# A change to a kernel

A Trainium2 kernel in raw Bass. Each change is traced through the code before it is run; then its result is given, and at the end why.

## The inputs

The reference program's inputs, by name, type and shape:

~~~text
x: float32 [3125, 256]
src: int32 [50000]
dst: int32 [50000]
L0_gnn_W1_l: float32 [256, 256]
L0_gnn_W1_r: float32 [256, 256]
L0_gnn_b1: float32 [256]
L0_gnn_W2_l: float32 [256, 256]
L0_gnn_W2_r: float32 [256, 256]
L0_gnn_b2: float32 [256]
L0_ffn_router_w: float32 [8, 256]
L0_ffn_w1: float32 [8, 256, 256]
L0_ffn_b1: float32 [8, 256]
L0_ffn_w2: float32 [8, 256, 256]
L0_ffn_b2: float32 [8, 256]
~~~

## The kernel

This version passes the check below. Parts that the changes do not touch are left out, as marked.

~~~python
from contextlib import ExitStack
import concourse.bass as bass
from concourse import mybir
F32 = mybir.dt.float32
F16 = mybir.dt.float16
I32 = mybir.dt.int32
U32 = mybir.dt.uint32
ALU = mybir.AluOpType
ACT = mybir.ActivationFunctionType
AX = mybir.AxisListType
RMAX = bass.bass_isa.ReduceOp.max
P = 128
EPS = 1e-5
EXPONENT_AT = 23
def build(nc, x, src, dst, w1l, w1r, b1, w2l, w2r, b2, router_w, ew1, eb1, ew2, eb2, out):
    N, D = x.shape
    E = src.shape[0]
    KD = D // P
    NT = -(-N // P)
    LAST = N - (NT - 1) * P
# ... lines 21 to 23 left out
    HALF = 2
    OF_BANK = 4
    NW = NT * P // WD
    NGROUP = NW // GW
    WPP = P
# ... lines 29 to 34 left out
    LN_PARTS = ((0, 2), (2, 6), (6, 12), (12, 18), (18, NT))
# ... lines 36 to 44 left out
    NE = router_w.shape[0]
    TOPK = 2
    BATCH = 4
    FIRST_OF = (0, 4, 8, 12, 16, 20, 23)
    NB = len(FIRST_OF)
    IN_BATCH = [b - a for a, b in zip(FIRST_OF, FIRST_OF[1:] + (NT,))]
# ... lines 51 to 57 stand in the diff
    MIN_ROUNDS = -(-TOPK * N // (PAIR * UNITS))
    MAX_ROUNDS = -(-MAX_PAIRS // UNITS)
    NTAB = UNITS * MAX_ROUNDS + 4
    MID_BATCH = 3
    XW = D + 8
    COEF, CHOSEN, NODE_ID = D, D + TOPK, D + 2 * TOPK
# ... lines 64 to 66 left out
    with ExitStack() as ctx:
        def sb(name, shape, dt):
            return ctx.enter_context(nc.sbuf_tensor(name, shape, dt))
        def sem(name):
            return ctx.enter_context(nc.semaphore(name))
        bank = [ctx.enter_context(nc.psum_tensor(f"bank{i}", [P, 512], F32)) for i in range(4, 8)]
        counts_ps = ctx.enter_context(nc.psum_tensor("counts_ps", [P, 4, 512], F32))
# ... lines 74 to 76 left out
        xs_dram = nc.dram_tensor("xs_dram", (NE * REGION + PAIR + TOPK * P, XW), F32, kind="Internal").ap()
        adj = sb("adj", [P, NT, AC], F16)
        y = sb("y", [P, NT, 2 * D], F16)
        w = sb("w", [P, KD, 2 * D], F32)
        biases = sb("biases", [P, 2 * D], F32)
        b1b, b2b = biases[:, 0:D], biases[:, D:2 * D]
        ident = sb("ident", [P, P], F32)
# ... lines 84 to 183 left out
        tok = ([w_flat[:, k * XW:(k + 1) * XW] for k in range(2 * KD - 1)] + [lo_t[:, 0:2 * XW].bitcast(F32)]
               + [later([XW], F32) for _ in range(KEPT - 2 * KD)])
        pad_t = biases[:, 0:XW]
        meta = key_t[:, 2 * NTAB:2 * NTAB + 2 * NB * BATCH * (XW - D)].bitcast(F32).rearrange("p (t c) -> p t c", c=XW - D)
# ... lines 188 to 190 left out
        rw_t = later([KD, NE], F32)
# ... lines 192 to 195 left out
        mix = later([BATCH, NE], U32)
        less = later([BATCH, NE], F32)
        ex = later([BATCH, NE], F32)
        pick = later([BATCH, TOPK], F32)
        mask = later([BATCH * TOPK, NE], F32)
        both = later_h([BATCH, NE])
        pairs_of = later_h([BATCH, NE])
        before = later_h([BATCH + 1, NE])
        esum = later([BATCH], F32)
        resum = later([BATCH], F32)
        prob = later([BATCH, TOPK], F32)
        base_e = later([NE], F32)
        pos = later([BATCH, NE], F32)
        posm = later([BATCH * TOPK, NE], F32)
        slot_f = later([BATCH * TOPK], F32)
        slots = later([NB * BATCH * TOPK], U32)
        node = later([NB * BATCH], F32)
        spare = later([TOPK], F32)
# ... lines 214 to 216 left out
        b1_t = later([KD, NE], F32)
        end_i = later([NE], I32)
        assert oh_used[0] <= 2 * GW * (P + KEYS)
        FREE_TILES = 2 * KD * D // P
        ew2_sb, eb2_sb = (adj[:, n * NE:(n + 1) * NE, 0:2 * KD * D].bitcast(F32) for n in range(2))
        ew1_sb = adj[:, 2 * NE:3 * NE, 0:2 * KD * D].bitcast(F32)
        assert 3 * NE <= NT and KD == 2
        def ew(of, e, k):
            return of[:, bass.ds(e, 1), k * D:(k + 1) * D].rearrange("p a n -> p (a n)")
        moe_used = [2 * KD * D]
        def expert(shape, dt):
            n = 2
            for d in shape:
                n *= d
            if moe_used[0] % AC == 0:
                moe_used[0] += 2 * KD * D
            if moe_used[0] // AC != (moe_used[0] + n - 1) // AC:
# ... lines 234 to 254 stand in the diff
        iota_j = key_t[:, 0:2 * NTAB].bitcast(I32)
        jf = expert([NTAB], F32)
        bound = expert([2 * NE], F32)
        weight = expert([2 * NE], F32)
        skip = expert([NE], F32)
        past = expert([2 * NE, NTAB], F32)
        landed = expert([2 * NE, NTAB], F32)
        skipped = expert([NE, NTAB], F32)
        tab_e = expert([NTAB], F32)
        tab_w = expert([NTAB], F32)
        tab_row = expert([NTAB], F32)
        tab_ef = expert([NTAB], F32)
        tab_ei = expert([NTAB], I32)
        tab_wi = expert([NTAB], I32)
        tab_ri = expert([NTAB], I32)
        nround_i = expert([2], I32)
        names = ["edges_in", "x_in", "w_in", "consts", "iota", "first_ge", "firsts", "chunk_ix", "start_ix",
# ... lines 272 to 277 left out
                 "held", "pool_held", "pool_step", "z1_in", "table", "ends", "padded", "zeros", "meta_in",
                 "ew_in", "b1_in", "xe_tr", "xe_t_in", "hid", "ge_in", "ye_ps", "ye_in",
                 "ysum_in", "rdeg_in", "w1_in"]
        S = {n: sem(n) for n in names}
        for n in ("next_in", "wl_in", "wr_in", "w2_in", "b_in", "var1_in", "rstd1_in", "rel_in"):
            S[n] = sem(n)
        x1_in = [sem(f"x1_in{c}") for c in range(len(X_PARTS))]
        z_out = [sem(f"z_out{q}") for q in range(2)]
        DIRECT = 2
        CHUNKS = ((0, 5), (5, 10), (10, 15), (15, 20), (20, NT - DIRECT))
        NQ = len(CHUNKS)
        y2_in = [sem(f"y2_in{c}") for c in range(NQ)]
        chain = sem("dve_chain")
# ... lines 291 to 297 stand in the diff
        runs_dst = dst[0:E].rearrange("(p c) -> p c", c=RUN)
        chunks = dst.rearrange("(p c) -> p c", c=CHUNK)
        runs_of_dst = dst.rearrange("(p c) -> p c", c=RUN)
        nrm_of = (nrm[:, :], xt[:, :])
        nrm_t_of = (nrm_t[:, :], zi[:, :])
        z_of = (zt[:, :], yo[:, :].bitcast(F32))
        out_of = (bank[1], bank[3])
        turned_of = (bank[0], bank[2])
        sizes = [(hi - lo) * WPP for lo, hi in PARTS]
        key_at = (counts_ps[0:RUN, 0, 0:sizes[0]], counts_ps[0:RUN, 3, 0:sizes[1]])
        lo_at = (counts_ps[0:RUN, 1, 0:sizes[0]], counts_ps[0:RUN, 3, sizes[1]:2 * sizes[1]])
        rel_at = (counts_ps[0:RUN, 2, 0:sizes[0]], counts_ps[0:RUN, 2, 0:sizes[1]])
        def tile_rows(ap, t):
            return ap[bass.ds(t * P, P), :]
        def all_z1(engine):
            for q in range(2):
                engine.wait_ge(z_out[q], 16 * len(range(q, NT, 2)))
        def groups_of(t):
            return range(NEED[t + LEAD - 1], NEED[t + LEAD]) if t + LEAD < NT else range(0)
        def pad_experts(engine, of):
            engine.wait_ge(S["ends"], 1)
# ... lines 319 to 327 stand in the diff
                lo, hi = X_PARTS[c]
                sp.dma_start(yx[:, lo:hi, :], x[lo * P:hi * P, :].rearrange("(t p) n -> p t n", p=P)
                             ).then_inc(x1_in[c], 16)
            def weights(to, of, done):
# ... lines 332 to 339 left out
            for b, v in ((b1b, b1), (b2b, b2)):
                sp.dma_start(b[:, :], v.rearrange("(a n) -> a n", a=1).to_broadcast((P, D))).then_inc(S["b_in"], 16)
# ... lines 342 to 344 left out
            sp.dma_start(yx[0:LAST, NT - 1, :], x[(NT - 1) * P:N, :]).then_inc(x1_in[-1], 16)
# ... lines 346 to 349 left out
            with sp.If(sp.value_load(flag_i[0:1, 0:1], min_val=0, max_val=1) == 1):
# ... lines 351 to 387 left out
            with sp.Fori(0, NE) as e:
                node_tile(e + FREE_TILES)
                sp.wait_ge(S["agg"], NT + FREE_TILES)
                sp.dma_start(ew2_sb[:, bass.ds(e, 1), :].rearrange("p a (k n) -> p (a k) n", n=D),
                             ew2[bass.ds(e, 1), :, :].rearrange("a (k p) n -> p (a k) n", p=P)
                             ).then_inc(S["ew_in"], 16)
                sp.dma_start(ew1_sb[:, bass.ds(e, 1), :].rearrange("p a (k n) -> p (a k) n", n=D),
                             ew1[bass.ds(e, 1), :, :].rearrange("a (k p) n -> p (a k) n", p=P)
                             ).then_inc(S["ew_in"], 16)
                sp.dma_start(ew(eb2_sb, e, 0), eb2[bass.ds(e, 1), :].to_broadcast((P, D))).then_inc(S["ew_in"], 16)
# ... lines 398 to 401 left out
            sp.dma_start(xt[0:LAST, :], x[(NT - 1) * P:N, :]).then_inc(S["x_in"], 16)
            sp.wait_ge(S["u_ready"], NT - 1)
            sp.dma_start(out[(NT - 2) * P:(NT - 1) * P, :], uo).then_inc(S["u_out"], 16)
            sp.wait_ge(S["u_ready"], NT)
# ... lines 406 to 440 stand in the diff
            g = nc.gpsimd
            g.iota(wstart, [[WD, NW]], base=0, channel_multiplier=0).then_inc(S["iota"], 1)
            g.iota(wlo_i, [[WD * WPP, NG]], base=-1, channel_multiplier=WD).then_inc(S["iota"], 1)
            g.iota(iota_4[:, :, :], [[1, P], [0, HALF]], base=1, channel_multiplier=0,
                   allow_small_or_imprecise_dtypes=True).then_inc(S["iota"], 1)
            pool.wait_ge(S["consts"], 1)
            g.affine_select(out=ident[:, :], in_=ident[:, :], compare_op=ALU.not_equal, fill=1.0, base=0,
                            pattern=[[-1, P]], channel_multiplier=1).then_inc(S["iota"], 1)
            def root_of(c):
                at = slice(*LN_PARTS[c])
                pool.wait_ge(S["var1_in"], c + 1)
                g.tensor_tensor(ln_scale[:, at], veps[:, at], minus_half[:, at], ALU.pow).then_inc(S["pool_step"], 1)
                pool.wait_ge(S["pool_step"], c + 1)
                g.tensor_tensor(ln_bias[:, at], ln_scale[:, at], nmean[:, at], ALU.mult).then_inc(S["rstd1_in"], 1)
            def run_gathers(part):
                pool.wait_ge(S["start_ix"], part + 1)
                for k in range(*PARTS[part]):
                    for r, v in ((run_d, runs_dst), (run_s, runs_src)):
                        g.indirect_dma_start(r[:, k, :], None, v,
                                             bass.IndirectOffsetOnAxis(ap=start_u[:, k:k + 1], axis=1)
# ... lines 461 to 464 left out
            for part, (lo, hi) in enumerate(PARTS):
                for k in range(lo, hi):
                    g.indirect_dma_start(crow[:, k, :], None, runs_of_dst,
                                         bass.IndirectOffsetOnAxis(ap=row_u[:, k:k + 1], axis=0)
# ... lines 469 to 478 left out
            g.iota(iota_j, [[1, NTAB]], base=0, channel_multiplier=0).then_inc(S["iota"], 1)
# ... lines 480 to 482 left out
            g.iota(spare, [[P, TOPK]], base=NE * REGION + PAIR, channel_multiplier=1,
                   allow_small_or_imprecise_dtypes=True).then_inc(S["iota"], 1)
            pool.wait_ge(S["iota"], 8)
            g.affine_select(out=spare, in_=spare, compare_op=ALU.is_ge, fill=0.0, base=-LAST,
                            pattern=[[0, TOPK]], channel_multiplier=1).then_inc(S["iota"], 1)
            g.iota(meta[:, :, NODE_ID - D:NODE_ID - D + 1], [[P, NB * BATCH], [0, 1]], base=0, channel_multiplier=1,
# ... lines 489 to 494 left out
            def scatter(t, j):
                pool.wait_ge(S["slots"], j + 1)
                pool.sem_inc(S["pool_held"], 1)
                for k in range(TOPK):
                    g.indirect_dma_start(xs_dram, bass.IndirectOffsetOnAxis(
                        ap=slots[:, t * TOPK + k:t * TOPK + k + 1], axis=0),
                        tok[t % KEPT], None).then_inc(scattered[t % 2], 16)
                if t > 0:
                    pool.wait_ge(scattered[(t - 1) % 2], ((t - 1) // 2 + 1) * (16 * TOPK))
# ... lines 504 to 512 stand in the diff
                if t == NT - 1:
                    scatter(*to_scatter[t - BATCH - 1])
                    scatter(*to_scatter[t - BATCH])
                root(t)
# ... lines 517 to 520 left out
            pool.wait_ge(S["table"], 1)
            pool.wait_ge(S["u_out"], 16 * NT)
            rounds = pool.value_load(nround_i[0:1, 0:1], min_val=MIN_ROUNDS, max_val=MAX_ROUNDS)
            with pool.Fori(0, rounds) as n:
                for u in range(UNITS):
# ... lines 526 to 538 stand in the diff
            group_onehots_now(group, slot)
        def group_onehots_now(group, slot):
            for oh, n, of in ((oh_src, P, lo_t), (oh_key, KEYS, key_t)):
                last = nc.vector.tensor_tensor(
                    oh[0:RUN, slot, :].rearrange("p (g k w) -> p g k w", k=n, w=HALF),
                    iota_4[0:RUN, 0:n, :].rearrange("p (g k) w -> p g k w", g=1).to_broadcast((RUN, GW // HALF, n, HALF)),
                    of[0:RUN, bass.ds(group * GW, GW)].rearrange("p (g a w) -> p g a w", a=1, w=HALF
                                                                 ).to_broadcast((RUN, GW // HALF, n, HALF)), ALU.is_equal)
            last.then_inc(S["onehot"], 1)
        def group_counts(pe, group, slot):
            pe.wait_ge(S["onehot"], group + 1)
            for g in range(GW // HALF):
                stat_g = oh_src[0:RUN, slot, g * HALF * P:(g + 1) * HALF * P].rearrange("p (k w) -> p k w", w=HALF)
                mov_g = oh_key[0:RUN, slot, g * HALF * KEYS:(g + 1) * HALF * KEYS].rearrange("p (k w) -> p k w", w=HALF)
                for h in range(HALF):
                    bank_of, at = divmod(g * HALF + h, OF_BANK)
                    last = nc.tensor.matmul(counts_ps[:, 2 * slot + bank_of, at * P:at * P + KEYS],
# ... lines 556 to 558 left out
        def group_keep(act, group, at):
            act.wait_ge(S["counted"], group + 1)
            nc.scalar.activation(
                adj[:, :, bass.ds(at, GW * WD)].rearrange("p b (h d) -> p b h d", d=WD),
                counts_ps[:, 2 * (group % 2):2 * (group % 2) + 2, :].rearrange("p g (w c) -> p (g w) c", w=OF_BANK)
                [:, :, 0:KEYS].rearrange("p h (b d) -> p b h d", d=WD),
                ACT.Copy).then_inc(S["adj_in"], 1)
        @block.vector
        def _(dve):
# ... lines 568 to 574 left out
            v.memset(ident[:, :], 0.0).then_inc(S["consts"], 1)
# ... lines 576 to 588 left out
            def stats(c, begun=0):
# ... lines 590 to 594 left out
                v.tensor_scalar(nmean[:, lo:hi], mv[:, lo:hi, 0:1].rearrange("p t a -> p (t a)"), -1.0, None, ALU.mult)
                v.tensor_scalar(veps[:, lo:hi], mv[:, lo:hi, 1:2].rearrange("p t a -> p (t a)"), EPS, None, ALU.add
                                ).then_inc(S["var1_in"], 1)
            def split_y(t, out_, scale, bias=None, root_to=zt[:, :], of=bank[1]):
                dve.wait_ge(S["hi_in"], t + 1)
                last = v.scalar_tensor_tensor(out_[0], of[:, 0:D], scale, out_[1], ALU.mult, ALU.subtract)
# ... lines 601 to 641 left out
            def keys(part):
# ... lines 643 to 646 left out
                v.tensor_tensor(key1[:, g_], key_f[:, g_], valid[:, g_], ALU.mult).then_inc(S["keys"], 1)
                v.scalar_tensor_tensor(flag[0:WPP, 2 + lo:2 + hi], rel[:, g_, RUN - 1:RUN].rearrange("p g a -> p (g a)"),
                                       float(WD), not_end[:, g_], ALU.is_le, ALU.mult).then_inc(S["flag_in"], 1)
            def turned_keys(part):
                lo, hi = PARTS[part]
                m, at = (hi - lo) * WPP, lo * WPP
# ... lines 653 to 665 left out
            v.tensor_reduce(scl[:, 0:1], counts_ps[:, 0, 0:D], AX.X, ALU.max).then_inc(S["wsum"], 1)
# ... lines 667 to 722 left out
            v.tensor_tensor(deg_eq, rel_t.rearrange("p (w a) -> p w a", a=1).to_broadcast((RUN, NW, WD)),
                            iota_4[0:RUN, 0:WD, 0:1].rearrange("p d a -> p a d").to_broadcast((RUN, NW, WD)),
                            ALU.is_equal).then_inc(S["deg_eq"], 1)
# ... lines 726 to 738 left out
            with dve.If(dve.value_load(flag_i[0:1, 0:1], min_val=0, max_val=1) == 1):
                n = [0]
                def then(ins, at=0):
                    n[0] += 1
                    ins.then_inc(S["all_keys"], 1)
                    dve.wait_ge(S["all_keys"], at + n[0])
# ... lines 745 to 757 left out
                with dve.Fori(0, NW) as wi:
                    at, links = wi * 5, n[0]
# ... lines 760 to 767 left out
                    dve.sem_inc(S["held"], 1)
# ... lines 769 to 783 left out
            dve.sem_inc(S["rdeg_in"], 1)
# ... lines 785 to 834 left out
            dve.sem_inc(S["sums_free"], 1)
            def x2_and_norm(t):
# ... lines 837 to 852 left out
                dve.sem_inc(S["held"], 1)
# ... lines 854 to 865 left out
            def choose(j):
# ... lines 867 to 870 left out
                dve.sem_inc(S["held"], 1)
# ... lines 872 to 898 left out
                v.tensor_tensor(meta[:, FIRST_OF[j]:FIRST_OF[j] + BATCH, COEF - D:CHOSEN - D], prob, each(resum, TOPK), ALU.mult)
            def place(j):
                dve.wait_ge(S["prefix"], j + 1)
                link(v.tensor_tensor(pos, bank[3][:, 0:BATCH * NE].rearrange("p (t e) -> p t e", e=NE),
                                     base_e.rearrange("p (a e) -> p a e", a=1).to_broadcast((P, BATCH, NE)), ALU.add))
                last = v.tensor_tensor(base_e, base_e, bank[3][:, BATCH * NE:(BATCH + 1) * NE], ALU.add)
# ... lines 905 to 907 left out
                for k in range(TOPK):
                    last = v.tensor_tensor(posm.rearrange("p (t k) e -> p t k e", k=TOPK)[:, :, k, :],
                                           mask.rearrange("p (t k) e -> p t k e", k=TOPK)[:, :, k, :], pos, ALU.mult)
                link(last)
                for q in range(IN_BATCH[j]):
                    t = FIRST_OF[j] + q
                    v.tensor_copy(tok[t % KEPT][:, D:XW], meta[:, t:t + 1, :].rearrange("p t c -> p (t c)"))
                link(v.tensor_reduce(slot_f, posm, AX.X, ALU.add))
                if j == NB - 1:
                    at = (IN_BATCH[j] - 1) * TOPK
                    link(v.scalar_tensor_tensor(slot_f[:, at:at + TOPK], slot_f[:, at:at + TOPK], node[:, LAST_AT:LAST_AT + 1],
                                                spare, ALU.mult, ALU.add))
                v.tensor_copy(slots[:, FIRST_OF[j] * TOPK:(FIRST_OF[j] + BATCH) * TOPK], slot_f).then_inc(S["slots"], 1)
            for t in range(NT):
# ... lines 922 to 927 left out
                if t % BATCH == 1 and 0 < j < NB - 1:
                    place(j - 1)
                    if j == MID_BATCH:
                        link(v.scalar_tensor_tensor(mid_f[:, 0, :], iota_e, -float(REGION), base_e, ALU.mult, ALU.add))
                        v.tensor_copy(mid_i[:, 0, :], mid_f[:, 0, :])
                        link(v.tensor_scalar(mid_i[:, 1, :], mid_f[:, 0, :], float(PAIR - 1), None, ALU.add))
                        link(v.tensor_scalar(mid_i, mid_i, PAIR.bit_length() - 1, None, ALU.logical_shift_right))
# ... lines 935 to 940 left out
            link(v.scalar_tensor_tensor(cnt, iota_e, -float(REGION), base_e, ALU.mult, ALU.add))
            link(v.tensor_scalar(nt_i, cnt, float(PAIR - 1), None, ALU.add))
            link(v.tensor_scalar(nt_i, nt_i, PAIR.bit_length() - 1, None, ALU.logical_shift_right))
# ... lines 944 to 954 left out
            v.tensor_scalar(skip, cum[0], -1.0, REGION / PAIR, ALU.mult, ALU.add)
            link(v.tensor_scalar(nround_i[:, 1:2], total, float(UNITS - 1), None, ALU.add))
            def over(a, n):
                return a.rearrange("p (e a) -> p e a", a=1).to_broadcast((P, n, NTAB))
            link(v.tensor_tensor(past, jf.rearrange("p (a j) -> p a j", a=1).to_broadcast((P, 2 * NE, NTAB)),
                                 over(bound, 2 * NE), ALU.is_ge))
            v.tensor_reduce(tab_e, past[:, 0:NE, :].rearrange("p e j -> p j e"), AX.X, ALU.add)
            link(v.tensor_tensor(skipped, past[:, 0:NE, :], over(skip, NE), ALU.mult))
            v.tensor_reduce(tab_row, skipped.rearrange("p e j -> p j e"), AX.X, ALU.add)
            link(v.tensor_tensor(landed, past, over(weight, 2 * NE), ALU.mult))
            v.tensor_scalar(tab_ef, tab_e, float(NE - 1), None, ALU.min)
            link(v.tensor_reduce(tab_w, landed.rearrange("p e j -> p j e"), AX.X, ALU.add))
            link(v.tensor_tensor(tab_row, tab_row, jf, ALU.add))
            v.tensor_scalar(tab_ri, tab_row, float(PAIR), float(NE * REGION), ALU.mult, ALU.min)
            v.tensor_copy(tab_ei, tab_ef)
            v.tensor_copy(tab_wi, tab_w)
            v.tensor_scalar(nround_i[:, 0:1], nround_i[:, 1:2], UNITS.bit_length() - 1, None, ALU.logical_shift_right).then_inc(S["table"], 1)
# ... lines 972 to 1012 stand in the diff
            pe.wait_ge(S["consts"], 2)
            def norms(q):
                for k in range(KD):
                    last = te.matmul(counts_ps[:, q, 0:D], ones, wsq[q][:, k, :], start=(k == 0), stop=(k == KD - 1))
                return last
            def turn(t):
# ... lines 1019 to 1021 left out
                for k in range(KD):
                    last = te.transpose(turned_of[t % 2][:, k * P:(k + 1) * P],
                                        nrm_of[t % 2][:, k * P:(k + 1) * P], ident[:, :])
                last.then_inc(S["nrm_tr"], 1)
            def project_x(t):
# ... lines 1027 to 1030 left out
                for k in range(KD):
                    last = te.matmul(out_of[t % 2][:, :], nrm_t_of[t % 2][:, k * P:(k + 1) * P], w[:, k, :],
                                     start=(k == 0), stop=(k == KD - 1))
                last.then_inc(S["projected"], 1)
            def turn_keys(part):
# ... lines 1036 to 1039 left out
                for to, a in ((rel_at[part], rel), (key_at[part], key1), (lo_at[part], lo1)):
                    for k in range(lo, hi):
                        last = te.transpose(to[:, (k - lo) * WPP:(k - lo + 1) * WPP], a[:, k, :], ident[:, :])
                last.then_inc(S["keys_tr"], 1)
            def first_chunks():
                pe.wait_ge(S["first_ge"], 1)
                for k in range(NG):
                    for j in range(FIRSTS):
                        last = te.matmul(counts_ps[0:WPP, 3, k:k + 1], below[:, j, k * WPP:(k + 1) * WPP],
                                         one_h[0:NCH, :], start=(j == 0), stop=(j == FIRSTS - 1))
                last.then_inc(S["firsts"], 1)
            def degrees():
# ... lines 1052 to 1054 left out
                for t in range(NT):
                    last = te.matmul(bank[2][:, DEG_AT + t:DEG_AT + t + 1], deg_flat[:, t * P:(t + 1) * P], one_h[0:RUN, :],
# ... lines 1057 to 1135 left out
            with pe.If(pe.value_load(flag_i[0:1, 0:1], min_val=0, max_val=1) == 1):
                pe.wait_ge(S["adj_in"], FIRST_GROUPS)
                pe.sem_inc(S["all_counted"], 2)
                with pe.Fori(0, NW) as wi:
# ... lines 1140 to 1142 left out
                    with pe.Fori(0, STEPS // 2) as i:
                        for q in range(2):
                            pe.wait_ge(S["all_onehot"], wi * STEPS + i * 2 + (q + 1))
                            for c in range(STEP):
                                last = te.matmul(counts_ps[:, 0, 0:KEYS], all_src[:, q, c, :],
                                                 all_key[:, q, c, :], start=False, stop=False)
                            last.then_inc(S["all_counted"], 1)
                    te.matmul(counts_ps[:, 0, 0:KEYS], zero_h, all_iota[:, 0:KEYS], start=False, stop=True
                              ).then_inc(S["all_window"], 1)
                pe.wait_ge(S["all_kept"], NW + 1)
                with pe.Fori(0, NT) as t:
                    for b in range(NT):
                        last = te.matmul(bank[2][:, bass.ds(t + DEG_AT, 1)], adj[:, b, bass.ds(t * P, P)], one_h[:, :],
# ... lines 1156 to 1163 left out
            phase2(NT - 1, freed=[hi - 1 for _, hi in CHUNKS])
# ... lines 1165 to 1168 left out
            def turn_token(t):
                pe.wait_ge(S["normed"], t + 1 + NT)
                pe.wait_ge(S["nrm_t_in"], t + 2 * NT)
                for c in range(KD):
                    last = te.transpose(bank[0][:, c * P:(c + 1) * P], tok[t % KEPT][:, c * P:(c + 1) * P], ident[:, :])
                last.then_inc(S["nrm_tr"], 1)
            def score(t):
# ... lines 1176 to 1180 left out
                for c in range(KD):
                    last = te.matmul(bank[1][:, q * NE:(q + 1) * NE], nrm_t[:, c * P:(c + 1) * P], rw_t[:, c, :],
                                     start=(c == 0), stop=(c == KD - 1))
                last.then_inc(S["logits"], 1)
            def prefix(j):
                pe.wait_ge(S["masks"], j + 1)
                te.matmul(bank[3][:, 0:BATCH * NE], tri, both.rearrange("p t e -> p (t e)"), start=True, stop=False)
                te.matmul(bank[3][:, 0:BATCH * NE], ones_h, before[:, 0:BATCH, :].rearrange("p t e -> p (t e)"),
                          start=False, stop=True)
                te.matmul(bank[3][:, BATCH * NE:(BATCH + 1) * NE], ones_h,
                          before[:, BATCH:, :].rearrange("p t e -> p (t e)"), start=True, stop=True
                          ).then_inc(S["prefix"], 1)
            def first_reads(b):
                for c, (lo, _) in enumerate(CHUNKS):
# ... lines 1195 to 1198 left out
            aggregate(0, counts_ps[:, 2, :], {4: [turn_last_hidden], 9: [lambda: project(2 * NT - 1)]}, first_reads)
            pe.wait_ge(S["rw_in"], 16 * KD)
            pe.wait_ge(S["iota"], 11)
            for t in range(1, NT):
# ... lines 1203 to 1210 left out
                if t == NT - 1:
                    between[16] = [lambda: turn_token(t - 1)]
                    between[NT - 3] = [lambda: score(t - 1)]
                    between[NT - 1] = [lambda: prefix(NB - 2)]
                aggregate(t, counts_ps[:, (t + 2) % SUMS, :], between)
# ... lines 1216 to 1227 stand in the diff
                pe.wait_ge(S["xe_t_in"], i + 1)
                for m in range(KD):
                    for k in range(KD):
                        last = te.matmul(hid_ps[s][:, m * PAIR:(m + 1) * PAIR], w1_of[s][:, k, m * P:(m + 1) * P],
                                         xe_t[s][:, k * PAIR:(k + 1) * PAIR], start=(k == 0), stop=(k == KD - 1))
                last.then_inc(S["hid"], 1)
            def result(i, s):
# ... lines 1235 to 1252 stand in the diff
                for u in range(UNITS):
# ... lines 1254 to 1260 stand in the diff
            def square(q, of, done):
                act.wait_ge(S[done], 16)
                a.activation(wsq[q], of, ACT.Square).then_inc(S["wsq"], 1)
            def norm_x(t):
# ... lines 1265 to 1268 left out
                a.activation(nrm_of[t % 2], yx[:, t, :], ACT.Identity, bias=ln_bias[:, t:t + 1], scale=ln_scale[:, t:t + 1]
                             ).then_inc(S["normed"], 1)
            def turn_x(t):
# ... lines 1272 to 1274 left out
                a.activation(nrm_t_of[t % 2], turned_of[t % 2][:, 0:D], ACT.Copy).then_inc(S["nrm_t_in"], 1)
            def turn(t, func):
                act.wait_ge(S["nrm_tr"], t + 1)
                act.wait_ge(S["projected"], t)
                a.activation(nrm_t[:, :], bank[0][:, 0:D], func).then_inc(S["nrm_t_in"], 1)
            def high(t, to, scale, of=bank[1]):
                act.wait_ge(S["projected"], t + 1)
                a.activation(to, of[:, 0:D], ACT.Copy, scale=scale).then_inc(S["hi_in"], 1)
            def outputs(t):
# ... lines 1284 to 1286 left out
                a.activation(z_of[t % 2], out_of[t % 2][:, D:2 * D], ACT.Copy).then_inc(S["z1_in"], 1)
                high(t, y[:, t, D:2 * D], scl_i[:, 8:9].bitcast(F32), out_of[t % 2])
            def turned_rel(part):
# ... lines 1290 to 1292 left out
                a.activation(rel_t[:, lo * WPP:lo * WPP + m], rel_at[part], ACT.Copy).then_inc(S["rel_in"], 1)
# ... lines 1294 to 1327 left out
            flagged = act.value_load(flag_i[0:1, 0:1], min_val=0, max_val=1)
            with act.If(flagged == 1):
                act.sem_inc(S["all_kept"], 1)
                with act.Fori(0, NW) as wi:
                    act.wait_ge(S["all_window"], wi + 1)
                    a.activation(adj[:, :, bass.ds(wi * WD, WD)],
                                 counts_ps[:, 0, 0:KEYS].rearrange("p (b d) -> p b d", d=WD), ACT.Copy
                                 ).then_inc(S["all_kept"], 1)
                act.wait_ge(S["all_kept"], NW + 1)
                act.sem_inc(S["all_done"], 1)
# ... lines 1338 to 1345 left out
            for t in range(NT):
# ... lines 1347 to 1355 left out
                if t == NT - DIRECT:
                    act.wait_ge(S["counted"], NGROUP)
                    for k in range(KD):
                        act.dma_start(rw_t[:, k, :], router_w[:, k * P:(k + 1) * P].rearrange("e p -> p e")
                                      ).then_inc(S["rw_in"], 16)
                    for k in range(KD):
# ... lines 1362 to 1372 left out
            def phase3(t):
                act.wait_ge(S["nrm_tr"], t + 1 + 2 * NT)
                a.activation(nrm_t[:, :], bank[0][:, 0:D], ACT.Copy).then_inc(S["nrm_t_in"], 1)
# ... lines 1376 to 1385 left out
            rounds = act.value_load(nround_i[0:1, 0:1], min_val=MIN_ROUNDS, max_val=MAX_ROUNDS)
            a.activation(scl[:, 14:15], scl[:, 8:9], ACT.Gelu)
            act.wait_ge(S["b1_in"], 16 * KD)
            def turn_rows(i, s):
                act.wait_ge(S["xe_tr"], i + 1)
                a.activation(xe_t[s], xt_ps[s], ACT.Copy).then_inc(S["xe_t_in"], 1)
            def gelu(i, s):
                e = act.value_load(tab_ei[0:1, bass.ds(i, 1)], min_val=0, max_val=NE - 1)
                act.wait_ge(S["hid"], i + 1)
                for m in range(KD):
                    last = a.activation(ge_t[s][:, m * PAIR:(m + 1) * PAIR], hid_ps[s][:, m * PAIR:(m + 1) * PAIR], ACT.Gelu,
# ... lines 1397 to 1420 stand in the diff
    import numpy as _np
    import concourse.bacc as _bacc
    from concourse import mybir as _mybir
    from concourse.bass_utils import run_bass_kernel_spmd as _run
# ... lines 1425 to 1435 left out
~~~

## The check

Each version is built for the chip and then run in the instruction-level simulator with its race detector on. The run must end, and the outputs must be finite and agree with the reference within bounds. A version can fail by a data race, a semaphore race, a deadlock, NaN or inf, wrong values, a read of memory that it has not written, or a refusal by the build. The simulator fills memory that was never written with NaN and refuses most reads of bytes that still belong to an earlier tile.

## Change 1, to the kernel above

~~~diff
--- before.py
+++ after.py
@@ -51,7 +51,7 @@
     KEPT = 2 * BATCH
     LAST_AT = (NB - 1) * BATCH + IN_BATCH[-1] - 1
     SUMS = 4
-    PAIR = 2 * P
+    PAIR = P
     REGION = N + PAIR + (-(N + PAIR)) % 16
     MAX_PAIRS = (TOPK * N) // PAIR + NE
     UNITS = 4
@@ -234,21 +234,19 @@
                 moe_used[0] = (moe_used[0] // AC + 1) * AC + 2 * KD * D
             assert moe_used[0] % AC + n <= AC
             return later(shape, dt, adj_flat, moe_used)
-        def halves(a):
-            return a.rearrange("p (h n) -> p h n", h=2)
-        xe = [halves(expert([2 * XW], F32)) for _ in range(2)]
+        xe = [expert([XW], F32) for _ in range(UNITS)]
         w1_of = [expert([KD, D], F32) for _ in range(2)]
         xe_t = [expert([KD * PAIR], F32) for _ in range(2)]
         ge_t = [expert([KD * PAIR], F32) for _ in range(2)]
-        ysum = [halves(expert([2 * D], F32)) for _ in range(2)]
-        ye = [halves(expert([2 * D], F32)) for _ in range(UNITS)]
-        xt_ps = [counts_ps[:, s, :] for s in range(2)]
-        hid_ps = [counts_ps[:, 2 + s, :] for s in range(2)]
-        y_ps = [halves(bank[2 + s][:, :]) for s in range(2)]
-        ids = [expert([2], U32) for _ in range(UNITS)]
-        match = [[expert([TOPK], F32) for _ in range(2)] for _ in range(2)]
-        tab_c = expert([2 * NTAB], F32)
-        tab_id = expert([2 * NTAB], F32)
+        ysum = [expert([D], F32) for _ in range(2)]
+        ye = [expert([D], F32) for _ in range(UNITS)]
+        xt_ps = [counts_ps[:, s, 0:KD * PAIR] for s in range(2)]
+        hid_ps = [counts_ps[:, 2 + s, 0:KD * PAIR] for s in range(2)]
+        y_ps = [bank[2 + s][:, 0:D] for s in range(2)]
+        ids = [expert([1], U32) for _ in range(UNITS)]
+        match = [expert([TOPK], F32) for _ in range(UNITS)]
+        tab_c = expert([NTAB], F32)
+        tab_id = expert([NTAB], F32)
         cnt = expert([NE], F32)
         nt_i = expert([NE], I32)
         cum = [expert([NE], F32) for _ in range(4)]
@@ -291,7 +289,7 @@
         chunk_in = [sem(f"chunk_in{q}") for q in range(2)]
         run_in = [sem(f"run_in{q}") for q in range(2)]
         scattered = [sem(f"scattered{q}") for q in range(2)]
-        xe_in = [sem(f"xe_in{s}") for s in range(2)]
+        xe_in = [sem(f"xe_in{u}") for u in range(UNITS)]
         ye_out = [sem(f"ye_out{u}") for u in range(UNITS)]
         block = ctx.enter_context(nc.Block())
         runs_src = src[0:E].rearrange("(p c) -> p c", c=RUN)
@@ -319,9 +317,7 @@
             engine.wait_ge(S["zeros"], 1)
             for e in of:
                 end = engine.value_load(end_i[0:1, e:e + 1], min_val=e * REGION, max_val=e * REGION + N)
-                engine.dma_start(xs_dram[bass.ds(end, PAIR), :].rearrange("(h p) n -> p h n", p=P),
-                                 pad_t.rearrange("p (h n) -> p h n", h=1).to_broadcast((P, 2, XW))
-                                 ).then_inc(S["padded"], 16)
+                engine.dma_start(xs_dram[bass.ds(end, PAIR), :], pad_t).then_inc(S["padded"], 16)
         @block.sync
         def _(sp):
             def x_part(c):
@@ -406,35 +402,30 @@
             sp.dma_start(out[(NT - 1) * P:, :], uo[0:LAST, :]).then_inc(S["u_out"], 16)
             pad_experts(sp, range(0, NE // 2))
             for u in range(UNITS):
-                sp.wait_ge(ye_out[u], 32)
+                sp.wait_ge(ye_out[u], 16)
             sp.wait_ge(S["table"], 1)
             def row_of(i):
                 return sp.value_load(tab_ri[0:1, bass.ds(i, 1)], min_val=0, max_val=NE * REGION)
-            def load_rows(row, s):
-                sp.dma_start(xe[s], xs_dram[bass.ds(row, PAIR), :].rearrange("(h p) n -> p h n", p=P)
-                             ).then_inc(xe_in[s], 16)
+            def load_rows(row, u):
+                sp.dma_start(xe[u], xs_dram[bass.ds(row, PAIR), :]).then_inc(xe_in[u], 16)
             first_row = row_of(0)
             sp.wait_ge(S["padded"], 16 * NE)
             for q in range(2):
                 sp.wait_ge(scattered[q], 16 * TOPK * len(range(q, NT, 2)))
             load_rows(first_row, 0)
-            load_rows(row_of(1), 1)
-            third_row = row_of(2)
-            sp.wait_ge(S["xe_tr"], 1)
-            sp.wait_ge(S["meta_in"], 1)
-            load_rows(third_row, 0)
+            for u in range(1, UNITS):
+                load_rows(row_of(u), u)
             rounds = sp.value_load(nround_i[0:1, 0:1], min_val=MIN_ROUNDS, max_val=MAX_ROUNDS)
             with sp.Fori(0, rounds) as n:
                 for u in range(UNITS):
-                    i, s = n * UNITS + u, u % 2
-                    row = row_of(i + 3)
-                    sp.wait_ge(S["xe_tr"], n * UNITS + (u + 2))
+                    row = row_of(n * UNITS + (u + UNITS))
+                    sp.wait_ge(S["xe_tr"], n * UNITS + (u + 1))
                     sp.sem_inc(S["held"], 1)
-                    sp.wait_ge(S["meta_in"], n * UNITS + (u + 2))
+                    sp.wait_ge(S["meta_in"], n * UNITS + (u + 1))
                     sp.sem_inc(S["held"], 1)
-                    load_rows(row, 1 - s)
+                    load_rows(row, u)
             for u in range(UNITS):
-                sp.wait_ge(ye_out[u], rounds * 32 + 32)
+                sp.wait_ge(ye_out[u], rounds * 16 + 16)
                 sp.sem_inc(S["held"], 1)
         @block.gpsimd
         def _(pool):
@@ -504,9 +495,8 @@
                     pool.sem_inc(S["tok_free"], 1)
             pool.wait_ge(S["zeros"], 1)
             for u in range(UNITS):
-                for h in range(2):
-                    at = NE * REGION + (2 * u + h) * (PAIR // 8)
-                    pool.dma_start(xs_dram[at:at + PAIR // 8, :], pad_t[0:PAIR // 8, :]).then_inc(ye_out[u], 16)
+                at = NE * REGION + u * (PAIR // UNITS)
+                pool.dma_start(xs_dram[at:at + PAIR // UNITS, :], pad_t[0:PAIR // UNITS, :]).then_inc(ye_out[u], 16)
             pool.sem_inc(S["tok_free"], KEPT)
             to_scatter = [(t0 + q, j) for j, t0 in enumerate(FIRST_OF) for q in range(IN_BATCH[j])]
             for t in range(NT):
@@ -526,13 +516,12 @@
                     i = n * UNITS + u
                     before_it = pool.value_load(tab_wi[0:1, bass.ds(i, 1)], min_val=0, max_val=MAX_PAIRS)
                     for q in range(UNITS):
-                        pool.wait_ge(ye_out[q], (before_it + (UNITS - 1 - q)) // UNITS * 32 + 32)
-                    for h in range(2):
-                        pool.wait_ge(S["ye_in"], n * (2 * UNITS) + (2 * u + h + 5))
-                        pool.sem_inc(S["pool_held"], 1)
-                        g.indirect_dma_start(out, bass.IndirectOffsetOnAxis(ap=ids[u][:, h:h + 1], axis=0), ye[u][:, h, :],
-                                             None, bounds_check=N - 1, oob_is_err=False, compute_op=ALU.add
-                                             ).then_inc(ye_out[u], 16)
+                        pool.wait_ge(ye_out[q], (before_it + (UNITS - 1 - q)) // UNITS * 16 + 16)
+                    pool.wait_ge(S["ye_in"], n * UNITS + (u + 3))
+                    pool.sem_inc(S["pool_held"], 1)
+                    g.indirect_dma_start(out, bass.IndirectOffsetOnAxis(ap=ids[u], axis=0), ye[u],
+                                         None, bounds_check=N - 1, oob_is_err=False, compute_op=ALU.add
+                                         ).then_inc(ye_out[u], 16)
         def group_onehots(dve, group, slot):
             if group >= 2:
                 dve.wait_ge(S["counted"], group - 1)
@@ -972,41 +961,39 @@
             dve.wait_ge(S["ew_in"], 16 * 3 * NE)
             dve.wait_ge(S["table"], 1)
             rounds = dve.value_load(nround_i[0:1, 0:1], min_val=MIN_ROUNDS, max_val=MAX_ROUNDS)
-            def keep_meta(i, s, arrived):
-                dve.wait_ge(xe_in[s], arrived)
-                v.tensor_copy(halves(tab_id[:, bass.ds(i * 2, 2)]), xe[s][:, :, NODE_ID:NODE_ID + 1])
-                for h in range(2):
-                    last = v.scalar_tensor_tensor(match[s][h], xe[s][:, h, CHOSEN:NODE_ID], tab_ef[:, bass.ds(i, 1)],
-                                                  xe[s][:, h, COEF:CHOSEN], ALU.is_equal, ALU.mult,
-                                                  accum_out=tab_c[:, bass.ds(i * 2 + h, 1)])
-                last.then_inc(S["meta_in"], 1)
+            def keep_meta(i, u, arrived):
+                dve.wait_ge(xe_in[u], arrived)
+                v.tensor_copy(tab_id[:, bass.ds(i, 1)], xe[u][:, NODE_ID:NODE_ID + 1])
+                v.scalar_tensor_tensor(match[u], xe[u][:, CHOSEN:NODE_ID], tab_ef[:, bass.ds(i, 1)],
+                                       xe[u][:, COEF:CHOSEN], ALU.is_equal, ALU.mult,
+                                       accum_out=tab_c[:, bass.ds(i, 1)]).then_inc(S["meta_in"], 1)
+            def keep_w1(i, s):
+                e = dve.value_load(tab_ei[0:1, bass.ds(i, 1)], min_val=0, max_val=NE - 1)
+                v.tensor_copy(w1_of[s].rearrange("p k n -> p (k n)"),
+                              ew1_sb[:, bass.ds(e, 1), :].rearrange("p a n -> p (a n)")).then_inc(S["w1_in"], 1)
             def result(i, n, u):
                 s = u % 2
                 e = dve.value_load(tab_ei[0:1, bass.ds(i, 1)], min_val=0, max_val=NE - 1)
                 dve.wait_ge(S["meta_in"], n * UNITS + (u + 1))
-                dve.wait_ge(ye_out[u], n * 32 + 32)
+                dve.wait_ge(ye_out[u], n * 16 + 16)
                 dve.sem_inc(S["held"], 1)
-                v.tensor_copy(ids[u], tab_id[:, bass.ds(i * 2, 2)])
-                dve.wait_ge(S["ye_in"], n * (2 * UNITS) + (2 * u + 2))
+                v.tensor_copy(ids[u], tab_id[:, bass.ds(i, 1)])
+                dve.wait_ge(S["ye_in"], n * UNITS + (u + 1))
                 dve.wait_ge(S["ye_ps"], n * UNITS + (u + 1))
-                v.tensor_tensor(ysum[s], y_ps[s], ew(eb2_sb, e, 0).rearrange("p (h n) -> p h n", h=1)
-                                .to_broadcast((P, 2, D)), ALU.add).then_inc(S["ysum_in"], 1)
-            def keep_w1(i, s):
-                e = dve.value_load(tab_ei[0:1, bass.ds(i, 1)], min_val=0, max_val=NE - 1)
-                v.tensor_copy(w1_of[s].rearrange("p k n -> p (k n)"),
-                              ew1_sb[:, bass.ds(e, 1), :].rearrange("p a n -> p (a n)")).then_inc(S["w1_in"], 1)
+                v.tensor_tensor(ysum[s], y_ps[s], ew(eb2_sb, e, 0), ALU.add).then_inc(S["ysum_in"], 1)
             keep_w1(0, 0)
             keep_w1(1, 1)
             keep_meta(0, 0, 16)
             keep_meta(1, 1, 16)
             dve.wait_ge(S["hid"], 1)
             keep_w1(2, 0)
-            keep_meta(2, 0, 32)
+            keep_meta(2, 2, 16)
+            keep_meta(3, 3, 16)
             with dve.Fori(0, rounds) as n:
                 for u in range(UNITS):
                     result(n * UNITS + u, n, u)
                     keep_w1(n * UNITS + (u + 3), 1 - u % 2)
-                    keep_meta(n * UNITS + (u + 3), 1 - u % 2, n * 32 + 16 * ((u + 3) // 2 + 1))
+                    keep_meta(n * UNITS + (u + UNITS), u, n * 16 + 32)
         @block.tensor
         def _(pe):
             te = nc.tensor
@@ -1216,12 +1203,10 @@
             turn_token(NT - 1)
             score(NT - 1)
             prefix(NB - 1)
-            def turn_rows(s, arrived):
-                pe.wait_ge(xe_in[s], arrived)
-                for h in range(2):
-                    for k in range(KD):
-                        last = te.transpose(xt_ps[s][:, k * PAIR + h * P:k * PAIR + (h + 1) * P],
-                                            xe[s][:, h, k * P:(k + 1) * P], ident[:, :])
+            def turn_rows(u, arrived):
+                pe.wait_ge(xe_in[u], arrived)
+                for k in range(KD):
+                    last = te.transpose(xt_ps[u % 2][:, k * P:(k + 1) * P], xe[u][:, k * P:(k + 1) * P], ident[:, :])
                 last.then_inc(S["xe_tr"], 1)
             def hidden(i, s):
                 pe.wait_ge(S["w1_in"], i + 1)
@@ -1235,18 +1220,18 @@
                 e = pe.value_load(tab_ei[0:1, bass.ds(i, 1)], min_val=0, max_val=NE - 1)
                 pe.wait_ge(S["ge_in"], i + 1)
                 pe.wait_ge(S["ysum_in"], i + 1)
-                for h in range(2):
-                    for m in range(KD):
-                        last = te.matmul(y_ps[s][:, h, :], ge_t[s][:, m * PAIR + h * P:m * PAIR + (h + 1) * P],
-                                         ew(ew2_sb, e, m), start=(m == 0), stop=(m == KD - 1))
+                for m in range(KD):
+                    last = te.matmul(y_ps[s], ge_t[s][:, m * PAIR:(m + 1) * PAIR],
+                                     ew(ew2_sb, e, m), start=(m == 0), stop=(m == KD - 1))
                 last.then_inc(S["ye_ps"], 1)
             pe.wait_ge(S["table"], 1)
             rounds = pe.value_load(nround_i[0:1, 0:1], min_val=MIN_ROUNDS, max_val=MAX_ROUNDS)
             turn_rows(0, 16)
             turn_rows(1, 16)
             hidden(0, 0)
-            turn_rows(0, 32)
+            turn_rows(2, 16)
             hidden(1, 1)
+            turn_rows(3, 16)
             pe.wait_ge(S["ew_in"], 16 * 3 * NE)
             pe.sem_inc(S["ysum_in"], 2)
             with pe.Fori(0, rounds) as n:
@@ -1254,7 +1239,7 @@
                     i, s = n * UNITS + u, u % 2
                     result(i, s)
                     hidden(i + 2, s)
-                    turn_rows(1 - s, n * 32 + 16 * ((u + 3) // 2 + 1))
+                    turn_rows(u, n * 16 + 32)
         @block.scalar
         def _(act):
             a = nc.scalar
@@ -1397,24 +1382,22 @@
                                         bias=b1_t[:, m, bass.ds(e, 1)])
                 last.then_inc(S["ge_in"], 1)
             def weigh(i, n, u):
-                s = u % 2
                 act.wait_ge(S["ysum_in"], i + 3)
-                act.wait_ge(ye_out[u], n * 32 + 32)
-                for h in range(2):
-                    a.activation(ye[u][:, h, :], ysum[s][:, h, :], ACT.Copy, scale=tab_c[:, bass.ds(i * 2 + h, 1)]
-                                 ).then_inc(S["ye_in"], 1)
-            act.sem_inc(S["ye_in"], 4)
+                act.wait_ge(ye_out[u], n * 16 + 16)
+                a.activation(ye[u], ysum[u % 2], ACT.Copy, scale=tab_c[:, bass.ds(i, 1)]).then_inc(S["ye_in"], 1)
+            act.sem_inc(S["ye_in"], 2)
             turn_rows(0, 0)
             turn_rows(1, 1)
             gelu(0, 0)
             turn_rows(2, 0)
             gelu(1, 1)
+            turn_rows(3, 1)
             with act.Fori(0, rounds) as n:
                 for u in range(UNITS):
                     i, s = n * UNITS + u, u % 2
                     weigh(i, n, u)
                     gelu(i + 2, s)
-                    turn_rows(i + 3, 1 - s)
+                    turn_rows(i + UNITS, s)
 _INS = ["x", "src", "dst", "L0_gnn_W1_l", "L0_gnn_W1_r", "L0_gnn_b1", "L0_gnn_W2_l", "L0_gnn_W2_r", "L0_gnn_b2",
         "L0_ffn_router_w", "L0_ffn_w1", "L0_ffn_b1", "L0_ffn_w2", "L0_ffn_b2"]
 def kernel(**inputs):
~~~

### Trace

1. The diff in order:
 - `PAIR = P`. This moves REGION, MAX_PAIRS, MIN/MAX_ROUNDS, NTAB, the size of `xs_dram` and the shifts.
 - Expert tiles lose their half axis. `xe` becomes four tiles of [XW]. `xt_ps`, `hid_ps` and `y_ps` take 256 columns of the same banks. `ids`, `match`, `tab_c` and `tab_id` change shape.
 - `xe_in` has four semaphores.
 - `pad_experts` moves one block.
 - SP: `ye_out` counts by 16, four first loads, lookahead 4.
 - Pool: one zeroing DMA per unit and one scatter-add per unit.
 - DVE: `keep_meta` and `result`, with a prologue of four metas.
 - PE: `turn_rows` by u with lookahead 4, and `result` without h.
 - ACT: `weigh` increments once, `sem_inc(S["ye_in"], 2)`, a fourth `turn_rows`.

2. Does the larger table fit? Here `3 * NE <= NT`, FIRST_OF ends at 23, and D is 256 from KD = 2. With NE = 8 and N near 3000 to 3200, MAX_PAIRS is 54 to 58, MAX_ROUNDS 14 or 15 and NTAB 60 or 64. `key_t` must hold 2*64 + 2*28*8 = 576 columns. NW is NT*P/WD, and `KEYS` must fit 128, so WD is at most 5 and NW about 640 or more. It fits. `past` needs 32*64 = 2048 half-words in a row that offers AC - 1024, at least 2176 at NT = 25; with N = 3000 it needs 1920 against 2048. Four `xe` take 2112, and `expert` moves a tile to the next row when it would cross. About 24 rows exist and roughly ten are needed. AC is in a left-out line, so this rests on the likely sizes.

3. Do table indices stay inside? The furthest is `n * UNITS + (u + UNITS)`, at most 4*(MAX_ROUNDS-1)+3+4 = 4*MAX_ROUNDS+3 = NTAB-1. `keep_w1` reaches one less. `tab_id` and `tab_c` have NTAB columns. Inside.

4. Are rows read that nobody wrote? A block past the end starts at row NE*REGION and reads 128 rows. The pool writes `at = NE * REGION + u * (PAIR // UNITS)`: rows 0-31, 32-63, 64-95, 96-127, all 128. SP waits `ye_out[u], 16` for each. For a real expert the last block ends at most 127 rows past its count, and padding covers 128 from `end`. `end` is at most e*REGION+N, and REGION is at least N+PAIR, so padding stays in the region. `spare` starts at NE*REGION+PAIR, and its 256 rows lie within the `TOPK * P` tail. The shift by `PAIR.bit_length() - 1` is 7. REGION/PAIR is a multiple of 1/8, exact in fp32.

5. Is `xe[u]` overwritten too early? SP at i loads block i+4 into xe[u] after `xe_tr >= i+1` and `meta_in >= i+1`. PE turns 0,1,2,3 and then i+4, so the increments follow block order; DVE metas also run 0,1,2,3, then i+4. At i=0 both waits cover block 0; at i=5 both cover block 5. Each `xe_in[u]` has at most one load in flight: the next load follows `xe_tr`, whose producer waited for the previous 16. Arrival for block 4 is 32 = `n * 16 + 32` at n=0. Right.

6. Does PE overwrite `xt_ps` before ACT has read it? Block 2 goes to bank 0 after `hidden(0,0)`, which waits `xe_t_in >= 1`. Block 3 goes to bank 1 after `hidden(1,1)`, which waits 2. In the loop, block i+4 follows `hidden(i+2)`, which waits `xe_t_in >= i+3`, so ACT has finished block i+2 in that bank. ACT may then read block i+3 in the other bank, so there is no bank collision.

7. Is `xe_t[s]` overwritten while PE reads it? ACT writes block 3 after `gelu(1,1)` (hid 2). In the loop it writes block i+4 after `gelu(i+2)`, which waits hid i+3, so `hidden(i+2)` is finished. `hid_ps[s]` is rewritten by `hidden(i+2)` after `result(i)` waited ge_in i+1. Closed.

8. Does `w1_of` hold? `keep_w1(i+3)` writes the half last read by `hidden(i+1)`. That precedes PE `result(i)`, whose completion DVE awaited with ye_ps i+1; the Trainium skill's TensorE page says matmuls complete in program order. Closed.

9. `ye_in`: it starts at 2 and gains 1 per unit. DVE at i waits i+1, that is weigh(i-2), the last reader of `ysum[s]`. Pool waits `n*4+u+3` = i+3, that is weigh(i). At i=0: 1 and 3; at i=5: 6 and 8. `y_ps[s]` is rewritten after ysum_in i+1, the sum of i-2. Both agree.

10. `ye_out[u]`: 16 from the zeroing, 16 per scatter. ACT and DVE wait n*16+16 before rewriting `ye[u]` and `ids[u]`, so at most one DMA per semaphore is in flight. Pool's `(before_it + (UNITS - 1 - q)) // UNITS * 16 + 16` counts earlier units congruent to q: before_it = 6 gives 2,2,1,1. SP ends at rounds*16+16. Within one expert each node occurs once, so unordered scatters there touch different rows. The lines that form `weight` and `bound` are left out.

11. RAW on DVE: `ids[u]` reads `tab_id` after `meta_in >= i+1`. `match[u]` is rewritten after that same wait. Pool reads `ids[u]` after weigh(i), which waited ysum_in i+3, whose producer follows the ids copy on DVE.

12. Is there a cycle at the start? PE turns 0,1, does hidden(0), turn 2, hidden(1), turn 3. ACT turns 0,1, gelu(0), turn 2, gelu(1), turn 3. The only DVE stop is hid 1, before `keep_w1(2, 0)`, and hidden(0) needs only w1_in 1 and xe_t_in 1. SP's first four loads wait for no consumer. hidden(2) needs w1_in 3 and xe_t_in 3, both from the prologues. No cycle.

13. Operands: `y_ps[s]` is [P,256] fp32 in one bank, accumulated over m from start to stop. In `hid_ps`, m=0 is complete before m=1 starts and clears the bits. Shapes of `ysum`, `ew(eb2_sb, e, 0)`, `ye` and the indirect source are all [P,D]. Two added semaphores are small against the 256 on the core, of which some are reserved.

14. No fault is found. The riskiest access is the load of block i+4 into `xe[u]`, closed by the waits for `xe_tr` and `meta_in` at i+1. What remains is the unseen arithmetic of `weight` and the table space. The forecast is a pass.

Verdict before the run: it passes the check (chance of passing: 84 in 100).

### Result

The version passed the check.

## Why change 1 passed

A near version failed with a data race:

~~~text
RaceCondition: Single-core race (core 0)
WRITE(adj) without proper synchronization with prior op WRITE(adj) which is DVE instruction #964, but this WRITE is only synchronized with DVE instructions through #961.
[cut]
~~~

From that version to this one:

~~~diff
--- before.py
+++ after.py
@@ -245,5 +245,5 @@
         y_ps = [bank[2 + s][:, 0:D] for s in range(2)]
         ids = [expert([1], U32) for _ in range(UNITS)]
-        match = [expert([TOPK], F32) for _ in range(2)]
+        match = [expert([TOPK], F32) for _ in range(UNITS)]
         tab_c = expert([NTAB], F32)
         tab_id = expert([NTAB], F32)
@@ -965,5 +965,5 @@
                 dve.wait_ge(xe_in[u], arrived)
                 v.tensor_copy(tab_id[:, bass.ds(i, 1)], xe[u][:, NODE_ID:NODE_ID + 1])
-                v.scalar_tensor_tensor(match[u % 2], xe[u][:, CHOSEN:NODE_ID], tab_ef[:, bass.ds(i, 1)],
+                v.scalar_tensor_tensor(match[u], xe[u][:, CHOSEN:NODE_ID], tab_ef[:, bass.ds(i, 1)],
                                        xe[u][:, COEF:CHOSEN], ALU.is_equal, ALU.mult,
                                        accum_out=tab_c[:, bass.ds(i, 1)]).then_inc(S["meta_in"], 1)
~~~

The place most likely to break was the prologue's scratch tile `match`. DVE now runs `keep_meta(0, 0, 16)`, `keep_meta(1, 1, 16)`, `keep_meta(2, 2, 16)` and `keep_meta(3, 3, 16)`, while SP's first four loads wait for no consumer. `dve.wait_ge(S["hid"], 1)` follows from `w1_in` 1, so it covers only `keep_w1(0, 0)` among these DVE writes.

With `match[u % 2]`, block 2 would rewrite `match[0]` with nothing proving that block 0's write had finished. The near run reports WRITE after WRITE in `adj`, the tensor holding these tiles. Counting `keep_w1(0, 0)` as #961 makes #964 block 0's `scalar_tensor_tensor`. That pairing is likely, since the message names no tile. Four `match` tiles give each prologue block its own bytes.

In the loop, `result` waits `meta_in` at `n * UNITS + (u + 1)` before `match[u]` is rewritten for block i+4.

The old kernel had two tiles per half, and its third load followed `sp.wait_ge(S["meta_in"], 1)`, so `keep_meta(2, 0, 32)` was ordered. The change removed that wait.

The rule comes from the message: a DVE write over an earlier DVE write needs synchronization. The code supplies the waits.

On a chip. No chip run of this version is shown, and a pass in the simulator leaves that open.

The trace in hindsight. Step 11 comes closest: "`match[u]` is rewritten after that same wait" is true in the loop. It leaves out the prologue, where four separate tiles make a wait needless. Step 12 even notes that the four loads wait for no consumer, without carrying that to `match`.

Step 12 is false in "The only DVE stop is hid 1": each `keep_meta` also stops at `dve.wait_ge(xe_in[u], arrived)` with 16. SP's loads satisfy these, so there is still no cycle.

Step 2 rested on assumed N, NE and AC, and step 10 left `weight` and `bound` unseen. The pass settles both for the tested inputs in the simulator.

To carry over. When a prologue gains lookahead and a load's wait on its consumer is removed, check every scratch output of the consumer, written-only ones included, for a reuse that the removed wait used to order.
